# A change to a kernel

A Trainium2 kernel in raw Bass. Each change is traced through the code before it is run; then its result is given, and at the end why.

## The reference

~~~python
import numpy as np
import jax
import jax.numpy as jnp
def _softmax(x, axis=-1):
    return jax.nn.softmax(x, axis=axis)
def _gelu(x):
    return jax.nn.gelu(x, approximate=True)
def _silu(x):
    return jax.nn.silu(x)
def _sigmoid(x):
    return jax.nn.sigmoid(x)
def _layernorm(x, axis=-1, eps=1e-05):
    m = jnp.mean(x, axis=axis, keepdims=True)
    v = jnp.var(x, axis=axis, keepdims=True)
    return (x - m) / jnp.sqrt(v + eps)
def _scatter_add(tgt, idx, src, axis=0):
    return tgt.at[idx].add(src)
def _segment_sum(src, seg, n):
    return jax.ops.segment_sum(src, seg, n)
kernel_name = 'mk_gnn_resnorm_d1_gnn_r8_119b18'
def setup_inputs(seed: int=0):
    np.random.seed(seed)
    _w = jnp.asarray
    def _rec_inputs():
        import jax
        import jax.numpy as jnp
        _gk = jax.random.key(seed)
        x = -0.0003713 + 1 * jax.random.normal(jax.random.fold_in(_gk, 1), (12500, 128), jnp.float32)
        _s = jax.random.randint(jax.random.fold_in(_gk, 2), (100000,), 0, 12500, jnp.int32)
        _d = jax.random.randint(jax.random.fold_in(_gk, 3), (100000,), 0, 12500, jnp.int32)
        _loop = jnp.arange(12500, dtype=jnp.int32)
        src = jnp.concatenate([_s, _d, _loop])
        dst = jnp.concatenate([_d, _s, _loop])
        _o = jnp.argsort(dst, stable=True)
        src = src[_o]
        dst = dst[_o]
        edge_type_8 = jax.random.randint(jax.random.fold_in(_gk, 12), (212500,), 0, 8, jnp.int32)
        return (x, src, dst, edge_type_8)
    x, src, dst, edge_type_8 = _rec_inputs()
    def _L0_gnn_setup():
        import jax, jax.numpy as jnp
        import numpy as np
        N_NODES = 12500
        N_EDGES = 75000
        HID = 128
        N_ETYPES = 8
        key = jax.random.key(seed)
        ks = jax.random.split(key, 10)
        s = 1.0 / np.sqrt(HID)
        return {'h': jax.random.normal(ks[0], (N_NODES, HID), dtype=jnp.float32), 'edge_index': jax.random.randint(ks[1], (2, N_EDGES), 0, N_NODES, dtype=jnp.int64), 'edge_type': jax.random.randint(ks[2], (N_EDGES,), 0, N_ETYPES, dtype=jnp.int64), 'message_W': jax.random.uniform(ks[3], (N_ETYPES, HID, HID), jnp.float32, -s, s), 'message_b': jax.random.uniform(ks[4], (N_ETYPES, HID), jnp.float32, -s, s), 'gru_w_ih': jax.random.uniform(ks[5], (3 * HID, HID), jnp.float32, -s, s), 'gru_w_hh': jax.random.uniform(ks[6], (3 * HID, HID), jnp.float32, -s, s), 'gru_b_ih': jax.random.uniform(ks[7], (3 * HID,), jnp.float32, -s, s), 'gru_b_hh': jax.random.uniform(ks[8], (3 * HID,), jnp.float32, -s, s)}
    _L0_gnn_all = _L0_gnn_setup()
    _L0_gnn_in = {k: v for k, v in _L0_gnn_all.items() if k in ('message_W', 'message_b', 'gru_w_ih', 'gru_w_hh', 'gru_b_ih', 'gru_b_hh')}
    del _L0_gnn_all
    return {'x': x, 'src': src, 'dst': dst, 'edge_type_8': edge_type_8, 'L0_gnn_message_W': _L0_gnn_in['message_W'], 'L0_gnn_message_b': _L0_gnn_in['message_b'], 'L0_gnn_gru_w_ih': _L0_gnn_in['gru_w_ih'], 'L0_gnn_gru_w_hh': _L0_gnn_in['gru_w_hh'], 'L0_gnn_gru_b_ih': _L0_gnn_in['gru_b_ih'], 'L0_gnn_gru_b_hh': _L0_gnn_in['gru_b_hh']}
def reference(x, src, dst, edge_type_8, L0_gnn_message_W, L0_gnn_message_b, L0_gnn_gru_w_ih, L0_gnn_gru_w_hh, L0_gnn_gru_b_ih, L0_gnn_gru_b_hh):
    import jax
    import jax.numpy as jnp
    def _L0_gnn_ref(h, edge_index, edge_type, message_W, message_b, gru_w_ih, gru_w_hh, gru_b_ih, gru_b_hh):
        import jax, jax.numpy as jnp
        import numpy as np
        N_NODES = 12500
        N_EDGES = 75000
        HID = 128
        N_ETYPES = 8
        num_nodes = h.shape[0]
        src, dst = (edge_index[0], edge_index[1])
        all_msgs = jnp.einsum('nh,thd->ntd', h, message_W) + message_b
        msg = all_msgs[src, edge_type]
        messages = jax.ops.segment_sum(msg, dst, num_segments=num_nodes)
        gi = messages @ gru_w_ih.T + gru_b_ih
        gh = h @ gru_w_hh.T + gru_b_hh
        i_r, i_z, i_n = jnp.split(gi, 3, axis=-1)
        h_r, h_z, h_n = jnp.split(gh, 3, axis=-1)
        r = jax.nn.sigmoid(i_r + h_r)
        z = jax.nn.sigmoid(i_z + h_z)
        n = jnp.tanh(i_n + r * h_n)
        return (1.0 - z) * n + z * h
    edge_index = jnp.stack([src, dst])
    x = _layernorm(x + _L0_gnn_ref(x, edge_index, edge_type_8, L0_gnn_message_W, L0_gnn_message_b, L0_gnn_gru_w_ih, L0_gnn_gru_w_hh, L0_gnn_gru_b_ih, L0_gnn_gru_b_hh), axis=-1)
    return x
_drawn_inputs = setup_inputs
def setup_inputs(seed=0):
    import zlib
    import numpy as np
    out = dict(_drawn_inputs(seed))
    spreads = {}
    factors = {'L0_gnn_gru_b_ih': 4.308, 'L0_gnn_gru_b_hh': 5.666}
    for name, (base, spread) in spreads.items():
        noise = np.random.default_rng([zlib.crc32(name.encode()), seed]).standard_normal(out[name].shape)
        drawn = base * np.exp(spread * noise) if base else spread * noise
        out[name] = jnp.asarray(drawn.astype(out[name].dtype))
    for name, factor in factors.items():
        out[name] = (out[name] * factor).astype(out[name].dtype)
    return out
~~~

## The kernel

This version passes the check below. Parts that the changes do not touch are left out, as marked.

~~~python
from contextlib import ExitStack
import concourse.bass as bass
from concourse import mybir
P = 128
F32 = mybir.dt.float32
BF16 = mybir.dt.bfloat16
I32 = mybir.dt.int32
ALU = mybir.AluOpType
ACT = mybir.ActivationFunctionType
AX = mybir.AxisListType.X
EPS = 1e-5
NEWTON = 3
def gnn_kernel(nc, x, src, dst, etype, w_msg, b_msg, w_ih, w_hh, b_ih, b_hh, out):
    ds = bass.ds
    NODES, HID = x.shape
    EDGES = src.shape[0]
    TYPES = w_msg.shape[0]
    TILES = -(-EDGES // P)
    NODE_TILES = -(-NODES // P)
    ROUND = -(-TILES // NODE_TILES)
# ... lines 21 to 26 stand in the diff
    LAST_GROUPS = 2
    assert sum(GROUPS) == ROUND and LAST == GROUPS[0] + GROUPS[1] and HID == P
    BLOCKS = -(-TILES // P)
    FULL = EDGES // P - (BLOCKS - 1) * P
    REST = EDGES % P
    COLS = BLOCKS * P
# ... lines 33 to 39 left out
    PARTS = 3
    acc = nc.dram_tensor("message_rows", (ACC_ROWS, HID), F32, kind="Internal").ap()
    ctx = ExitStack()
    with ctx:
        def sb(name, shape, dt=F32):
            return ctx.enter_context(nc.sbuf_tensor(name, shape, dt))
        def pb(name):
            return ctx.enter_context(nc.psum_tensor(name, [P, 512], F32))
        def sem(name):
            return ctx.enter_context(nc.semaphore(name))
        dst_rows = sb("dst_rows", [P, BLOCKS, P], I32)
        src_rows = sb("src_rows", [P, BLOCKS, P], I32)
        type_rows = sb("type_rows", [P, BLOCKS, P], I32)
        src_f = sb("src_f", [P, BLOCKS, P])
        type_f = sb("type_f", [P, BLOCKS, P])
        rel_f = sb("rel_f", [P, BLOCKS, P])
# ... lines 56 to 61 stand in the diff
        round_dst = sb("round_dst", [NODE_TILES, ROUND], I32)
        round_off = sb("round_off", [NODE_TILES, ROUND])
        round_rise = sb("round_rise", [NODE_TILES, ROUND])
        bound = sb("bound", [1, NODE_TILES], I32)
# ... lines 66 to 68 left out
        bad = sb("bad", [P, 10])
        bad_sum = sb("bad_sum", [1, 1])
        fits = sb("fits", [1, 1], I32)
        ident = sb("ident", [P, P])
# ... lines 73 to 80 stand in the diff
        b_type = sb("b_type", [P, HID])
        b_wide = sb("b_wide", [P, TYPES * HID])
        w_ih_rows = sb("w_ih_rows", [P, 3, HID])
        w_hh_rows = sb("w_hh_rows", [P, 3, HID])
# ... lines 85 to 90 left out
        bias_part = [sb(f"bias_part{n}", [1, 512], BF16) for n in range(PARTS)]
        bias_parts = sb("bias_parts", [P, 512], BF16)
        rows012 = sb("rows012", [P, P], BF16)
# ... lines 94 to 137 stand in the diff
        g_types = sb("g_types", [P, TYPES])
        g_rows = sb("g_rows", [P, HID])
        g_rows_T = g_square[1]
        g_same = g_square[2]
        g_before = g_square[3]
# ... lines 143 to 145 left out
        g_row = sb("g_row", [P, 1], I32)
        g_msg = g_square[4]
# ... lines 148 to 157 stand in the diff
        src_in = sem("src_in")
        type_in = sem("type_in")
        weights_in = sem("weights_in")
        consts = sem("consts")
        zeroed = sem("zeroed")
# ... lines 163 to 168 left out
        bias_in = sem("bias_in")
        banks_zero = sem("banks_zero")
# ... lines 171 to 176 stand in the diff
        turned_copied = sem("turned_copied")
        bad_ready = sem("bad_ready")
# ... lines 179 to 188 stand in the diff
        onehot_ready = [sem(f"onehot_ready{c}") for c in range(3)]
# ... lines 190 to 195 stand in the diff
        x_in = sem("x_in")
        last_x_in = sem("last_x_in")
# ... lines 198 to 234 left out
        TURNS = [(a, b0, min(4, BLOCKS - b0)) for a in range(3) for b0 in range(0, BLOCKS, 4)]
        PAIR = (NODE_TILES - 2, NODE_TILES - 1)
        assert LAG == len(PAIR)
        N_FILLED = 5
        N_CONSTS = 6
        N_ZEROED = 5
        def load_flag(engine):
            engine.wait_ge(fits_ready, 1)
            return nc.values_load(fits[0:1, 0:1], engines=[engine.engine], min_val=0, max_val=1,
                                  skip_runtime_bounds_check_because="it is a product of comparisons")
        def groups_of(last):
            return range(LAST_GROUPS if last else 3)
        def of(j):
            return int(isinstance(j, int) and j == NODE_TILES - 1)
        def since(r, first):
            return not isinstance(r, int) or r >= first
# ... lines 251 to 261 left out
        def wait_used(engine, semaphore, count):
            if not (isinstance(count, int) and count == 0):
                engine.wait_ge(semaphore, count)
        @block.sync
        def _(sp):
# ... lines 267 to 274 left out
            sp.dma_start(src_rows[:, 0, :], src[0:P * P].rearrange("(p e) -> p e", e=P)).then_inc(src0_in, 16)
            sp.dma_start(dst_rows[:, 0, :], dst[0:P * P].rearrange("(p e) -> p e", e=P)).then_inc(dst_in, 16)
            sp.wait_ge(filled, N_FILLED)
            load_rows(dst_rows, dst, dst_in)
            load_rows(src_rows, src, src_in)
            sp.dma_start(type_rows[:, 0, :], etype[0:P * P].rearrange("(p e) -> p e", e=P)).then_inc(type_in, 16)
            load_rows(type_rows, etype, type_in)
            sp.wait_ge(zeroed, N_ZEROED)
            sp.dma_start(w_ih_rows[:, :, :], w_ih.rearrange("(a p) h -> p a h", p=P)).then_inc(weights_in, 16)
            sp.dma_start(w_hh_rows[:, :, :], w_hh.rearrange("(a p) h -> p a h", p=P)).then_inc(weights_in, 16)
            sp.dma_start(w_type[:, :, :], w_msg.rearrange("t h d -> h t d")).then_inc(weights_in, 16)
            sp.dma_start(b_type[0:TYPES, :], b_msg).then_inc(weights_in, 16)
            sp.dma_start(b_wide[0:1, :], b_msg.rearrange("(o t) d -> o (t d)", o=1)).then_inc(weights_in, 16)
            sp.dma_start(bi_row[0:1, :], b_ih.rearrange("(o n) -> o n", o=1)).then_inc(weights_in, 16)
            sp.dma_start(bh_row[0:1, :], b_hh.rearrange("(o n) -> o n", o=1)).then_inc(weights_in, 16)
            def load_x(j, n=P, own=False):
                wait_used(sp, x_kept, 0 if own else j)
                sp.dma_start(x_next[own][0:n, :], x[ds(j * P, n), :]).then_inc(last_x_in if own else x_in, 16)
            def store_out(j, n=P, own=False):
                sp.wait_ge(out_ready, j + 1)
                sp.dma_start(out[ds(j * P, n), :], out_tile[own][0:n, :]).then_inc(out_stored, 16)
            def node_tiles(own):
                load_x(0)
                sp.wait_ge(bias_split, 1)
                for n in range(PARTS):
                    sp.dma_start(bias_parts[n:n + 1, :], bias_part[n][0:1, :]).then_inc(bias_in, 16)
                with sp.Fori(0, NODE_TILES - 3) as j:
                    load_x(j + 1)
# ... lines 303 to 309 stand in the diff
                    load_x(NODE_TILES - 1, NODE_LAST, own)
                store_out(NODE_TILES - 2)
                store_out(NODE_TILES - 1, NODE_LAST, own)
                sp.wait_ge(out_stored, 16 * NODE_TILES)
            flag = load_flag(sp)
            with sp.If(flag):
                node_tiles(own=True)
            with sp.Else():
                sp.wait_ge(g_added, 16 * (TILES + 1))
                def load_acc(j):
                    wait_used(sp, g_acc_copied, j)
                    sp.dma_start(g_acc[:, :], acc[ds(j * P, P), :]).then_inc(g_acc_in, 16)
                each_node_tile(sp, load_acc)
                node_tiles(own=False)
        @block.gpsimd
# ... lines 325 to 331 stand in the diff
            pool.wait_ge(consts, 5)
            nc.gpsimd.affine_select(out=ident[:], in_=ident[:], compare_op=ALU.not_equal, fill=1.0, base=0,
                                    pattern=[[-1, P]], channel_multiplier=1)
            nc.gpsimd.affine_select(out=earlier[:], in_=ones[:], compare_op=ALU.is_gt, fill=0.0, base=0,
                                    pattern=[[-1, P]], channel_multiplier=1).then_inc(consts, 1)
            def gather_group(due, c):
                pool.wait_ge(idx_ready[c], due)
                for k in range(START[c], START[c] + GROUPS[c]):
# ... lines 340 to 342 left out
                    ).then_inc(gathered[k], 16)
# ... lines 344 to 373 left out
        def _(act):
            act.wait_ge(src0_in, 16)
            nc.scalar.activation(src_f[:, 0, :], src_rows[:, 0, :], ACT.Copy).then_inc(src0_f_ready, 1)
            act.wait_ge(src0_turned, 1)
            for c in range(3):
                nc.scalar.activation(idx[:, START[c]:START[c] + GROUPS[c]], xt[0][:, START[c]:START[c] + GROUPS[c]],
                                     ACT.Copy).then_inc(idx_ready[c], 1)
# ... lines 381 to 392 left out
            nc.scalar.activation(src_f[:, 1:BLOCKS, :], src_rows[:, 1:BLOCKS, :], ACT.Copy).then_inc(src_f_ready, 1)
            def next_indices(r, c):
# ... lines 395 to 411 stand in the diff
                    act.wait_ge(turned, n + 1)
                    nc.scalar.activation((src_T, rel_T, type_T)[a][:, b0 * P:(b0 + nb) * P],
                                         agg[n % 3][:, 0:nb * P], ACT.Copy).then_inc(turned_copied, 1)
            per_index = len(TURNS) // 3
# ... lines 416 to 447 stand in the diff
                if not s:
                    wait_used(act, gates_ready, j)
                nc.scalar.activation(x_T[s][:, :], xt[s][:, 0:P], ACT.Copy).then_inc(xt_copied, 1)
                act.wait_ge(*nodes_added)
                nc.scalar.activation(messages[s][:, :], messages_T[:, ds(j * P, P)], ACT.Copy).then_inc(messages_copied, 1)
            def keep_x(j):
                wait_used(act, out_ready, j)
                nc.scalar.activation(x_tile[0][:, :], x_next[0][:, :], ACT.Copy).then_inc(x_kept, 1)
            def finish_rz(j):
                s = of(j)
                act.wait_ge(gates_ready, j + 1)
                nc.scalar.activation(rz[s][:, :], gates[s][:, 0:2 * HID], ACT.Sigmoid).then_inc(rz_ready, 1)
            def finish_n(j):
                s = of(j)
                act.wait_ge(pre_ready, j + 1)
                nc.scalar.activation(t_n[s][:, :], t_pre[s][:, :], ACT.Tanh).then_inc(n_ready, 1)
            def finish(j, nodes_added):
                finish_copies(j, nodes_added)
                keep_x(j)
                finish_rz(j)
                finish_n(j)
# ... lines 469 to 502 stand in the diff
                for j in PAIR:
                    finish_copies(j, (added, NODE_TILES))
                keep_x(PAIR[0])
# ... lines 506 to 509 left out
            with act.Else():
                for n in range(4):
                    nb = min(4, BLOCKS - 4 * n)
                    act.wait_ge(g_turned, n + 1)
                    nc.scalar.activation(g_dst_T[:, n * 512:n * 512 + nb * P], agg[n % 3][:, 0:nb * P],
                                         ACT.Copy).then_inc(g_turned_copied, 1)
                with act.Fori(0, TILES) as i:
                    act.wait_ge(g_xt_ready, i + 1)
                    nc.scalar.activation(g_rows_T[:, :], agg[0][:, 0:P], ACT.Copy).then_inc(g_xt_copied, 1)
                    act.wait_ge(g_sum_ready, i + 1)
                    nc.scalar.activation(g_sum[:, :], msg[:, 0:HID], ACT.Copy).then_inc(g_sum_copied, 1)
                with act.Fori(0, NODE_TILES) as j:
                    act.wait_ge(g_acc_turned, j + 1)
                    nc.scalar.activation(messages_T[:, ds(j * P, P)], agg[0][:, 0:P], ACT.Copy).then_inc(g_acc_copied, 1)
                each_node_tile(act, lambda j: finish(j, (g_acc_copied, NODE_TILES)))
        @block.vector
        def _(dve):
            steps = [0]
            def step(ins):
                steps[0] += 1
                ins.then_inc(prep, 1)
                dve.wait_ge(prep, steps[0])
            nc.vector.memset(zeros_f[:], 0.0).then_inc(zeroed, 1)
# ... lines 533 to 539 left out
            nc.vector.memset(bias_parts[:], 0.0).then_inc(zeroed, 1)
            for c in range(3):
                last = nc.vector.memset(type_mask[c][:], 0.0)
            last.then_inc(zeroed, 1)
            step(nc.vector.memset(row0[:], 0.0))
            nc.vector.memset(row0[0:1, :], 1.0).then_inc(zeroed, 1)
            step(nc.vector.memset(rows012[:], 0.0))
            nc.vector.memset(rows012[0:PARTS, :], 1.0).then_inc(zeroed, 1)
            step(nc.vector.memset(extremes[:], 0.0))
            nc.vector.memset(messages_T[:, LOTS[1]:LOTS[2]], 0.0).then_inc(messages_zero, 1)
            def check_spans():
                dve.wait_ge(dst_in, 64)
                nc.vector.tensor_tensor(rel_f[:, :, :], dst_rows[:, :, :],
                                        dst_rows[:, :, 0:1].broadcast_to([P, BLOCKS, P]), ALU.subtract).then_inc(rel_ready, 1)
                dve.wait_ge(rel_ready, 1)
                b = BLOCKS - 1
                for a, op in enumerate((ALU.max, ALU.min)):
# ... lines 557 to 559 left out
                    last = nc.vector.tensor_reduce(extremes[0:FULL, 3 * a + 2:3 * a + 3], rel_f[0:FULL, b, REST:P], AX, op)
# ... lines 561 to 563 left out
            def check_tiles():
                dve.wait_ge(first_in, 4 * 16)
                dve.wait_ge(consts, N_CONSTS)
# ... lines 567 to 575 left out
                nc.vector.tensor_reduce(extremes[0:NODE_TILES, 6:7], round_off[:, :], AX, ALU.max)
                nc.vector.tensor_reduce(extremes[0:NODE_TILES, 7:8], round_rise[:, 0:ROUND - 1], AX, ALU.min)
                nc.vector.tensor_reduce(extremes[0:1, 8:9], seam[0:1, 0:NODE_TILES - 1], AX, ALU.min)
                step(nc.vector.tensor_reduce(extremes[0:1, 9:10], ahead[0:1, :], AX, ALU.min))
                nc.vector.tensor_scalar(bad[:, 6:7], extremes[:, 6:7], float(WINDOW - SPAN), None, ALU.is_gt)
# ... lines 581 to 587 stand in the diff
                off = offset[0:1, :].rearrange("p (i k) -> p i k", k=ROUND)
                for a, n in zip(START, GROUPS):
                    last = nc.vector.tensor_tensor(off[:, :, a:a + n], first[:, :, a:a + n],
                                                   first[:, :, a:a + 1].broadcast_to([1, NODE_TILES, n]), ALU.subtract)
                last.then_inc(offset_ready, 1)
            def zero_last_lot():
                nc.vector.memset(messages_T[:, LOTS[3]:LOTS[4]], 0.0).then_inc(messages_zero, 1)
            def split_bias():
# ... lines 596 to 601 left out
                nc.vector.tensor_tensor(gate_bias[0:1, 0:2 * HID], bi_row[0:1, 0:2 * HID], bh_row[0:1, 0:2 * HID], ALU.add)
                nc.vector.tensor_copy(gate_bias[0:1, 2 * HID:3 * HID], bi_row[0:1, 2 * HID:GATE])
                bias_step(nc.vector.tensor_copy(gate_bias[0:1, 3 * HID:4 * HID], bh_row[0:1, 2 * HID:GATE]))
                bias_step(nc.vector.tensor_copy(bias_part[0][0:1, :], gate_bias[0:1, :]))
                bias_step(nc.vector.tensor_tensor(bias_rest[0:1, :], gate_bias[0:1, :], bias_part[0][0:1, :], ALU.subtract))
# ... lines 607 to 647 stand in the diff
                                        skip_runtime_bounds_check_because="a dst of a real edge")
                         for c in range(groups)]
                dve.wait_ge(applied, r + 1)
                for c, node in enumerate(nodes):
                    ins = nc.vector.tensor_tensor(messages_T[:, ds(node, WINDOW)], messages_T[:, ds(node, WINDOW)],
# ... lines 653 to 656 left out
                ins.then_inc(added, 1)
# ... lines 658 to 680 left out
            def finish_pre(*js):
                for j in js:
                    s = of(j)
                    dve.wait_ge(rz_ready, j + 1)
                    nc.vector.tensor_tensor(t_rh[s][:, :], rz[s][:, 0:HID], gates[s][:, 3 * HID:4 * HID],
                                            ALU.mult).then_inc(rh_ready, 1)
                for j in js:
                    s = of(j)
                    dve.wait_ge(rh_ready, j + 1)
                    nc.vector.tensor_tensor(t_pre[s][:, :], t_rh[s][:, :], gates[s][:, 2 * HID:3 * HID],
                                            ALU.add).then_inc(pre_ready, 1)
            def finish_out(*js):
                for j in js:
                    s = of(j)
                    dve.wait_ge(n_ready, j + 1)
                    nc.vector.tensor_tensor(t_d[s][:, :], x_tile[s][:, :], t_n[s][:, :], ALU.subtract).then_inc(d_ready, 1)
                for j in js:
                    s = of(j)
                    dve.wait_ge(d_ready, j + 1)
                    nc.vector.tensor_tensor(t_zd[s][:, :], t_d[s][:, :], rz[s][:, HID:2 * HID], ALU.mult).then_inc(zd_ready, 1)
                for j in js:
                    s = of(j)
                    dve.wait_ge(zd_ready, j + 1)
                    nc.vector.tensor_tensor(t_h[s][:, :], t_zd[s][:, :], t_n[s][:, :], ALU.add).then_inc(h_ready, 1)
                for j in js:
                    s = of(j)
                    dve.wait_ge(h_ready, j + 1)
                    nc.vector.tensor_tensor(t_y[s][:, :], t_h[s][:, :], x_tile[s][:, :], ALU.add).then_inc(y_ready, 1)
                for j in js:
                    s = of(j)
                    dve.wait_ge(y_ready, j + 1)
                    nc.vector.bn_stats(stats[s][:, :], t_y[s][:, :]).then_inc(stats_ready, 1)
                for j in js:
# ... lines 714 to 716 left out
                    nc.vector.bn_aggr(mean_var[s][:, :], stats[s][:, :]).then_inc(mv_ready, 1)
                dve.wait_ge(mv_ready, js[-1] + 1)
                inverse_root(js)
                for j in js:
# ... lines 721 to 724 left out
                    nc.vector.tensor_scalar(out_tile[s][:, :], t_y[s][:, :], mean_var[s][:, 0:1], rstd[s][:, 0:1],
                                            ALU.subtract, ALU.mult).then_inc(out_ready, 1)
            def finish(j):
                finish_pre(j)
                finish_out(j)
            def round_(r, last):
# ... lines 731 to 761 stand in the diff
                each_round(dve, round_)
                finish_pre(NODE_TILES - LAG - 1)
                add_messages(NODE_TILES - 1, LAST_GROUPS)
                finish_out(NODE_TILES - LAG - 1)
                finish_pre(*PAIR)
                finish_out(*PAIR)
            with dve.Else():
                dve.wait_ge(turned_copied, len(TURNS))
# ... lines 770 to 774 left out
                with dve.Fori(0, TILES) as i:
# ... lines 776 to 781 left out
                    nc.vector.tensor_copy(g_idx[:, :], src_T[:, ds(i, 1)]).then_inc(g_idx_ready, 1)
                    g(nc.vector.tensor_copy(g_col[:, :], g_dst_T[:, ds(i, 1)]))
                    nc.vector.tensor_copy(g_wide[:, :], g_col[:, 0:1].broadcast_to([P, P])).then_inc(g_wide_ready, 1)
# ... lines 785 to 791 left out
                    g(nc.vector.tensor_tensor(g_rise[:, :], g_col[:, :], spare_f[:, :], ALU.subtract))
                    nc.vector.scalar_tensor_tensor(out=g_row[:, :], in0=g_rise[:, :], scalar=g_first[:, 0:1],
                                                   in1=spare_f[:, :], op0=ALU.mult, op1=ALU.add)
# ... lines 795 to 801 stand in the diff
                        if t < TYPES - 1:
                            g(ins)
# ... lines 804 to 809 left out
        def _(pe):
            pe.wait_ge(consts, N_CONSTS)
            pe.wait_ge(src0_f_ready, 1)
            nc.tensor.transpose(xt[0][:, 0:P], src_f[:, 0, :], ident[:, :]).then_inc(src0_turned, 1)
            for n, (a, b0, nb) in enumerate(TURNS):
                if n >= 3:
                    pe.wait_ge(turned_copied, n - 2)
                pe.wait_ge((src_f_ready, rel_ready, type_f_ready)[a], 1)
                for b in range(nb):
                    last = nc.tensor.transpose(agg[n % 3][:, b * P:(b + 1) * P],
                                               (src_f, rel_f, type_f)[a][:, b0 + b, :], ident[:, :])
# ... lines 821 to 827 stand in the diff
                    last = nc.tensor.transpose(bank[:, a * P:(a + 1) * P], w[:, a, :], ident[:, :])
                last.then_inc(turned, 1)
            pe.wait_ge(turned_copied, len(TURNS) + 2)
            pe.wait_ge(zeroed, N_ZEROED)
# ... lines 832 to 838 stand in the diff
                if isinstance(r, int) and r == 0:
# ... lines 840 to 862 stand in the diff
                                 start=True, stop=False)
                for t in range(TYPES):
                    last = nc.tensor.matmul(out_cols, w_type[:, t, :], sums[:, t, 0:groups, :].rearrange("p c n -> p (c n)"),
                                            start=False, stop=t == TYPES - 1)
                last.then_inc(applied, 1)
            def turn_x(j):
# ... lines 869 to 874 left out
                nc.tensor.transpose(xt[s][:, 0:P], x_next[s][:, :], ident[:, :]).then_inc(xt_ready, 1)
            def make_gates(j):
# ... lines 877 to 879 left out
                if isinstance(j, int) and j == 0:
                    pe.wait_ge(bias_in, PARTS * 16)
# ... lines 882 to 887 left out
                nc.tensor.matmul(out_cols[:, 0:GATE], messages[s][:, :], w_ih_T[:, :], start=False, stop=True).then_inc(gates_ready, 1)
# ... lines 889 to 910 left out
            with pe.Else():
                pe.wait_ge(g_dst_f, 1)
                for n in range(4):
                    if n == 3:
                        pe.wait_ge(g_turned_copied, 1)
                    for b in range(4 * n, min(4 * n + 4, BLOCKS)):
                        last = nc.tensor.transpose(agg[n % 3][:, (b % 4) * P:(b % 4 + 1) * P], rel_f[:, b, :], ident[:, :])
                    last.then_inc(g_turned, 1)
                pe.wait_ge(g_turned_copied, 4)
                with pe.Fori(0, TILES) as i:
                    pe.wait_ge(g_wide_ready, i + 1)
                    nc.tensor.transpose(agg[1][:, 0:P], g_wide[:, :], ident[:, :])
# ... lines 923 to 929 stand in the diff
                                                w_type[:, 4 * h:4 * h + 4, :].rearrange("p t d -> p (t d)"),
                                                start=False, stop=True)
                    last.then_inc(g_prod_ready, 1)
                    pe.wait_ge(g_msg_ready, i + 1)
                    nc.tensor.matmul(msg[:, 0:HID], g_same[:, :], g_msg[:, :], start=True, stop=True).then_inc(g_sum_ready, 1)
                def turn_acc(j):
                    pe.wait_ge(g_acc_in, (j + 1) * 16)
                    wait_used(pe, g_acc_copied, j)
                    nc.tensor.transpose(agg[0][:, 0:P], g_acc[:, :], ident[:, :]).then_inc(g_acc_turned, 1)
# ... lines 939 to 958 left out
~~~

## The check

Each version is built for the chip and then run in the instruction-level simulator with its race detector on. The run must end, and the outputs must be finite and agree with the reference within bounds. A version can fail by a data race, a semaphore race, a deadlock, NaN or inf, wrong values, a read of memory that it has not written, or a refusal by the build. The simulator fills memory that was never written with NaN and refuses most reads of bytes that still belong to an earlier tile.

## Change 1, to the kernel above

~~~diff
--- before.py
+++ after.py
@@ -21,6 +21,7 @@
     GROUPS = (6, 6, 5)
     START = (0, 6, 12)
     SPAN = 16
+    CODES = SPAN * TYPES
     WINDOW = 64
     LAG = 2
     LAST = TILES - (NODE_TILES - 1) * ROUND
@@ -56,6 +57,7 @@
         src_T = sb("src_T", [P, COLS])
         type_T = sb("type_T", [P, COLS])
         rel_T = sb("rel_T", [P, COLS])
+        code_T = sb("code_T", [P, COLS])
         ROW = NODE_TILES * ROUND
         first_dst = sb("first_dst", [1, ROW], I32)
         offset = sb("offset", [1, ROW], I32)
@@ -73,8 +75,8 @@
         ones = sb("ones", [P, P])
         row0 = sb("row0", [P, P])
         earlier = sb("earlier", [P, P])
-        iota_i = sb("iota_i", [P, SPAN], I32)
-        iota_f = sb("iota_f", [P, SPAN])
+        iota_i = sb("iota_i", [P, CODES], I32)
+        iota_f = sb("iota_f", [P, CODES])
         spare_i = sb("spare_i", [P, 1], I32)
         spare_f = sb("spare_f", [P, 1])
         w_type = sb("w_type", [P, TYPES, HID])
@@ -94,44 +96,36 @@
         zeros_f = sb("zeros_f", [P, 512])
         idx = sb("idx", [P, ROUND], I32)
         rows = sb("rows", [P, ROUND, HID])
-        rest = [sb(f"rest{c}", [P, n, HID]) for c, n in enumerate(GROUPS)]
-        parts = [sb(f"parts{c}", [P, n, PARTS, HID], BF16) for c, n in enumerate(GROUPS)]
         node_mask = [sb(f"node_mask{c}", [P, n, SPAN], BF16) for c, n in enumerate(GROUPS)]
         type_mask = [sb(f"type_mask{c}", [P, n, P], BF16) for c, n in enumerate(GROUPS)]
-        onehot = [sb(f"onehot{c}", [P, n, SPAN, TYPES], BF16) for c, n in enumerate(GROUPS)]
+        onehot = [sb(f"onehot{c}", [P, n, CODES]) for c, n in enumerate(GROUPS)]
         sums = sb("sums", [P, TYPES, 3, WINDOW])
         counts = sb("counts", [P, 3, WINDOW])
         messages_T = sb("messages_T", [P, ACC_ROWS])
-        def squares(tile, n):
-            return [tile[:, k * P:(k + 1) * P] for k in range(n)]
-        free = (squares(rows[:, START[2]:, :].rearrange("p n d -> p (n d)"), GROUPS[2])
-                + squares(rest[2][:, :, :].rearrange("p n d -> p (n d)"), GROUPS[2])
-                + squares(parts[2][:, :, :, :].rearrange("p n a d -> p (n a d)").bitcast(F32), 3))
-        x_next = [sb("x_next", [P, HID]), free[0]]
-        x_tile = [sb("x_tile", [P, HID]), free[0]]
-        x_T = [sb("x_T", [P, P]), free[1]]
-        messages = [sb("messages", [P, P]), free[2]]
-        out_tile = [sb("out_tile", [P, HID]), free[3]]
-        t_y = [sb("t_y", [P, HID]), free[4]]
-        rz = [sb("rz", [P, 2 * HID]), rest[2][:, 0:2, :].rearrange("p n d -> p (n d)")]
-        t_rh = [sb("t_rh", [P, HID]), free[7]]
-        t_pre = [sb("t_pre", [P, HID]), free[8]]
-        t_n = [sb("t_n", [P, HID]), free[9]]
-        t_d = [sb("t_d", [P, HID]), free[10]]
-        t_zd = [sb("t_zd", [P, HID]), free[11]]
-        t_h = [sb("t_h", [P, HID]), free[12]]
-        def two(name, cols, dt=F32):
+        def pair(name, cols, dt=F32):
             return [sb(f"{name}{s}", [P, cols], dt) for s in range(2)]
-        stats = two("stats", nc.vector.BN_STATS_DIM)
-        mean_var = two("mean_var", nc.vector.BN_AGGR_DIM)
-        var_eps = two("var_eps", 1)
-        half_bits = two("half_bits", 1, I32)
-        root_a = two("root_a", 1)
-        root_b = two("root_b", 1)
-        rstd = two("rstd", 1)
+        x_next = pair("x_next", HID)
+        x_tile = pair("x_tile", HID)
+        x_T = pair("x_T", P)
+        messages = pair("messages", P)
+        out_tile = pair("out_tile", HID)
+        t_y = pair("t_y", HID)
+        rz = pair("rz", 2 * HID)
+        t_rh = pair("t_rh", HID)
+        t_pre = pair("t_pre", HID)
+        t_n = pair("t_n", HID)
+        t_d = pair("t_d", HID)
+        t_zd = pair("t_zd", HID)
+        t_h = pair("t_h", HID)
+        stats = pair("stats", nc.vector.BN_STATS_DIM)
+        mean_var = pair("mean_var", nc.vector.BN_AGGR_DIM)
+        var_eps = pair("var_eps", 1)
+        half_bits = pair("half_bits", 1, I32)
+        root_a = pair("root_a", 1)
+        root_b = pair("root_b", 1)
+        rstd = pair("rstd", 1)
         g_dst_T = src_f[:, :, :].rearrange("p b e -> p (b e)")
-        g_square = [onehot[c][:, :, :, :].rearrange("p n s t -> p (n s t)").bitcast(F32)[:, k * P:(k + 1) * P]
-                    for c in range(2) for k in range(3)]
+        g_square = [onehot[0][:, k, :] for k in range(GROUPS[0])]
         g_idx = sb("g_idx", [P, 1], I32)
         g_col = sb("g_col", [P, 1])
         g_wide = g_square[0]
@@ -148,10 +142,11 @@
         g_sum = g_square[5]
         g_acc = sb("g_acc", [P, HID])
         agg = [pb(f"agg{c}") for c in range(3)]
-        cnt = [pb(f"cnt{c}") for c in range(2)]
+        cnt = pb("cnt")
+        codes = pb("codes")
         msg = pb("msg")
         gates = [pb("gates"), agg[2]]
-        xt = [pb("xt"), cnt[1]]
+        xt = [pb("xt"), cnt]
         filled = sem("filled")
         dst_in = sem("dst_in")
         first_in = sem("first_in")
@@ -171,6 +166,8 @@
         messages_zero = sem("messages_zero")
         offset_ready = sem("offset_ready")
         rel_ready = sem("rel_ready")
+        codes_ready = sem("codes_ready")
+        code_T_ready = sem("code_T_ready")
         src_f_ready = sem("src_f_ready")
         type_f_ready = sem("type_f_ready")
         turned = sem("turned")
@@ -179,10 +176,6 @@
         bad_summed = sem("bad_summed")
         fits_ready = sem("fits_ready")
         gathered = [sem(f"gathered{k}") for k in range(ROUND)]
-        hi_ready = [sem(f"hi_ready{c}") for c in range(3)]
-        rest_ready = [sem(f"rest_ready{c}") for c in range(3)]
-        mid_ready = [sem(f"mid_ready{c}") for c in range(3)]
-        lo_ready = [sem(f"lo_ready{c}") for c in range(3)]
         idx_ready = [sem(f"idx_ready{c}") for c in range(3)]
         node_mask_ready = [sem(f"node_mask_ready{c}") for c in range(3)]
         type_mask_ready = [sem(f"type_mask_ready{c}") for c in range(3)]
@@ -190,6 +183,8 @@
         tiles_done = [sem(f"tiles_done{c}") for c in range(3)]
         sums_read = [sem(f"sums_read{c}") for c in range(3)]
         sums_copied = [sem(f"sums_copied{c}") for c in range(3)]
+        counts_read = sem("counts_read")
+        counts_copied = sem("counts_copied")
         applied = sem("applied")
         window_added = [sem(f"window_added{c}") for c in range(2)]
         added = sem("added")
@@ -303,7 +298,6 @@
                     store_out(j)
                 load_x(NODE_TILES - 2)
                 if own:
-                    sp.wait_ge(rest_ready[2], NODE_TILES - 1)
                     load_x(NODE_TILES - 1, NODE_LAST, own)
                 store_out(NODE_TILES - 3)
                 if not own:
@@ -325,7 +319,7 @@
         def _(pool):
             nc.gpsimd.memset(ident[:], 0.0).then_inc(consts, 1)
             nc.gpsimd.memset(ones[:], 1.0).then_inc(consts, 1)
-            nc.gpsimd.iota(iota_i[:], pattern=[[1, SPAN]], base=0, channel_multiplier=0).then_inc(consts, 1)
+            nc.gpsimd.iota(iota_i[:], pattern=[[1, CODES]], base=0, channel_multiplier=0).then_inc(consts, 1)
             nc.gpsimd.iota(bound[:], pattern=[[P, NODE_TILES]], base=-P * (LAG - 1),
                            channel_multiplier=0).then_inc(consts, 1)
             nc.gpsimd.iota(spare_i[:], pattern=[[0, 1]], base=NODES, channel_multiplier=1).then_inc(consts, 1)
@@ -395,17 +389,6 @@
                 a = r * ROUND + START[c]
                 nc.scalar.activation(idx[:, START[c]:START[c] + GROUPS[c]], src_T[:, ds(a, GROUPS[c])],
                                      ACT.Copy).then_inc(idx_ready[c], 1)
-            def hi_part(r, c):
-                for k in range(START[c], START[c] + GROUPS[c]):
-                    act.wait_ge(gathered[k], (r + 1) * 16)
-                wait_used(act, tiles_done[c], r)
-                nc.scalar.activation(parts[c][:, :, 0, :], rows[:, START[c]:START[c] + GROUPS[c], :],
-                                     ACT.Copy).then_inc(hi_ready[c], 1)
-            def mid_part(r, c, more):
-                act.wait_ge(rest_ready[c], r + 1)
-                nc.scalar.activation(parts[c][:, :, 1, :], rest[c][:, :, :], ACT.Copy).then_inc(mid_ready[c], 1)
-                if more:
-                    next_indices(r + 1, c)
             def copy_turned(first, last):
                 for n in range(first, last):
                     a, b0, nb = TURNS[n]
@@ -416,32 +399,30 @@
             copy_turned(0, per_index)
             act.wait_ge(type_in, 64)
             nc.scalar.activation(type_f[:, :, :], type_rows[:, :, :], ACT.Copy).then_inc(type_f_ready, 1)
-            hi_part(0, 0)
-            copy_turned(per_index, per_index + 2)
-            act.wait_ge(turned_copied, 1)
-            mid_part(0, 0, True)
-            copy_turned(per_index + 2, len(TURNS))
-            hi_part(0, 1)
+            copy_turned(per_index, len(TURNS))
             act.wait_ge(turned, len(TURNS) + 2)
             nc.scalar.activation(w_ih_T[:, :], gates[0][:, 0:GATE], ACT.Copy).then_inc(turned_copied, 1)
             nc.scalar.activation(w_hh_T[:, :], msg[:, 0:GATE], ACT.Copy).then_inc(turned_copied, 1)
-            mid_part(0, 1, True)
-            hi_part(0, 2)
             act.wait_ge(zeroed, 1)
             nc.scalar.activation(messages_T[:, LOTS[2]:LOTS[3]].rearrange("p (n w) -> p n w", w=P),
                                  zeros_f[:, 0:P].unsqueeze(1).broadcast_to([P, (LOTS[3] - LOTS[2]) // P, P]),
                                  ACT.Copy).then_inc(messages_zero, 1)
-            def zero_banks(c):
-                nc.scalar.activation(agg[c][:, :], zeros_f[:, :], ACT.Copy)
-                return nc.scalar.activation(cnt[c % 2][:, 0:WINDOW], zeros_f[:, 0:WINDOW], ACT.Copy)
+            def zero_sums(c):
+                return nc.scalar.activation(agg[c][:, :], zeros_f[:, :], ACT.Copy)
+            def zero_counts():
+                return nc.scalar.activation(cnt[:, 0:3 * WINDOW], zeros_f[:, 0:3 * WINDOW], ACT.Copy)
             def copy_sums(r, c):
                 act.wait_ge(tiles_done[c], r + 1)
                 wait_used(act, applied, r)
                 nc.scalar.activation(sums[:, :, c, :],
-                                     agg[c][:, :].rearrange("p (n t) -> p t n", t=TYPES), ACT.Copy)
-                nc.scalar.activation(counts[:, c, :], cnt[c % 2][:, 0:WINDOW], ACT.Copy).then_inc(sums_read[c], 1)
+                                     agg[c][:, :].rearrange("p (n t) -> p t n", t=TYPES), ACT.Copy).then_inc(sums_read[c], 1)
                 act.wait_ge(sums_read[c], r + 1)
-                zero_banks(c).then_inc(sums_copied[c], 1)
+                zero_sums(c).then_inc(sums_copied[c], 1)
+            def copy_counts(r):
+                nc.scalar.activation(counts[:, :, :], cnt[:, 0:3 * WINDOW].rearrange("p (c n) -> p c n", c=3),
+                                     ACT.Copy).then_inc(counts_read, 1)
+                act.wait_ge(counts_read, r + 1)
+                zero_counts().then_inc(counts_copied, 1)
             def finish_copies(j, nodes_added):
                 s = of(j)
                 act.wait_ge(xt_ready, j + 1)
@@ -469,34 +450,24 @@
             def round_(r, last):
                 def more(c):
                     return not last and (c < LAST_GROUPS or not isinstance(r, int) or r + 1 < NODE_TILES - 1)
-                if since(r, 1):
-                    hi_part(r, 0)
-                    copy_sums(r - 1, 2)
-                    mid_part(r, 0, more(0))
-                    hi_part(r, 1)
-                    if since(r, LAG + 1):
+                for c in groups_of(last):
+                    copy_sums(r, c)
+                    if more(c):
+                        next_indices(r + 1, c)
+                    if c == 0 and since(r, LAG + 1):
                         finish_rz(r - LAG - 1)
-                    mid_part(r, 1, more(1))
-                else:
-                    mid_part(r, 2, more(2))
-                if since(r, LAG + 1):
-                    finish_n(r - LAG - 1)
-                copy_sums(r, 0)
-                if since(r, 1) and not last:
-                    hi_part(r, 2)
-                copy_sums(r, 1)
-                if since(r, LAG):
-                    finish_copies(r - LAG, (added, r))
-                if since(r, 1) and not last:
-                    mid_part(r, 2, more(2))
-                if since(r, LAG):
-                    keep_x(r - LAG)
+                    if c == 1 and since(r, LAG + 1):
+                        finish_n(r - LAG - 1)
+                    if c == 1 and since(r, LAG):
+                        finish_copies(r - LAG, (added, r))
+                        keep_x(r - LAG)
+                copy_counts(r)
             flag = load_flag(act)
             with act.If(flag):
                 act.wait_ge(turned_copied, len(TURNS))
-                zero_banks(0)
-                zero_banks(1)
-                nc.scalar.activation(agg[2][:, :], zeros_f[:, :], ACT.Copy).then_inc(banks_zero, 1)
+                for c in range(3):
+                    zero_sums(c)
+                zero_counts().then_inc(banks_zero, 1)
                 each_round(act, round_)
                 finish_rz(NODE_TILES - LAG - 1)
                 finish_n(NODE_TILES - LAG - 1)
@@ -581,7 +552,7 @@
                 nc.vector.tensor_scalar(bad[:, 7:10], extremes[:, 7:10], 0.0, None, ALU.is_lt).then_inc(bad_ready, 1)
             def decide():
                 dve.wait_ge(bad_summed, 1)
-                step(nc.vector.tensor_reduce(bad_sum[0:1, 0:1], cnt[0][0:1, 0:10], AX, ALU.add))
+                step(nc.vector.tensor_reduce(bad_sum[0:1, 0:1], cnt[0:1, 0:10], AX, ALU.add))
                 nc.vector.tensor_scalar(fits[0:1, 0:1], bad_sum[0:1, 0:1], 0.5, None, ALU.is_lt).then_inc(fits_ready, 1)
             def make_offsets():
                 first = first_dst[0:1, :].rearrange("p (i k) -> p i k", k=ROUND)
@@ -607,41 +578,27 @@
                 bias_step(nc.vector.tensor_copy(bias_part[1][0:1, :], bias_rest[0:1, :]))
                 nc.vector.tensor_tensor(bias_part[2][0:1, :], bias_rest[0:1, :], bias_part[1][0:1, :],
                                         ALU.subtract).then_inc(bias_split, 1)
-            def rest_part(r, c):
-                dve.wait_ge(hi_ready[c], r + 1)
-                wait_used(dve, lo_ready[c], r)
-                nc.vector.tensor_tensor(rest[c][:, :, :], rows[:, START[c]:START[c] + GROUPS[c], :],
-                                        parts[c][:, :, 0, :], ALU.subtract).then_inc(rest_ready[c], 1)
-            def lo_part(r, c):
-                dve.wait_ge(mid_ready[c], r + 1)
-                nc.vector.tensor_tensor(parts[c][:, :, 2, :], rest[c][:, :, :],
-                                        parts[c][:, :, 1, :], ALU.subtract).then_inc(lo_ready[c], 1)
             check_spans()
             check_tiles()
             decide()
-            rest_part(0, 0)
             make_offsets()
             nc.vector.tensor_copy(iota_f[:, :], iota_i[:, :])
             step(nc.vector.tensor_copy(spare_f[:, :], spare_i[:, :]))
-            lo_part(0, 0)
-            rest_part(0, 1)
-            lo_part(0, 1)
+            nc.vector.tensor_copy(codes[:, 0:CODES], iota_f[:, :]).then_inc(codes_ready, 1)
             def masks(r, c):
                 n, a = GROUPS[c], r * ROUND + START[c]
                 wait_used(dve, tiles_done[c], r)
                 nc.vector.tensor_tensor(
                     node_mask[c][:, :, :], rel_T[:, ds(a, n)].unsqueeze(2).broadcast_to([P, n, SPAN]),
-                    iota_f[:, :].unsqueeze(1).broadcast_to([P, n, SPAN]), ALU.is_equal).then_inc(node_mask_ready[c], 1)
+                    codes[:, 0:SPAN].unsqueeze(1).broadcast_to([P, n, SPAN]), ALU.is_equal).then_inc(node_mask_ready[c], 1)
                 nc.vector.tensor_tensor(
                     type_mask[c][:, :, 0:TYPES], type_T[:, ds(a, n)].unsqueeze(2).broadcast_to([P, n, TYPES]),
-                    iota_f[:, 0:TYPES].unsqueeze(1).broadcast_to([P, n, TYPES]),
+                    codes[:, 0:TYPES].unsqueeze(1).broadcast_to([P, n, TYPES]),
                     ALU.is_equal).then_inc(type_mask_ready[c], 1)
-                dve.wait_ge(node_mask_ready[c], r + 1)
-                dve.wait_ge(type_mask_ready[c], r + 1)
                 nc.vector.tensor_tensor(
-                    onehot[c][:, :, :, :], node_mask[c][:, :, :].unsqueeze(3).broadcast_to([P, n, SPAN, TYPES]),
-                    type_mask[c][:, :, 0:TYPES].unsqueeze(2).broadcast_to([P, n, SPAN, TYPES]),
-                    ALU.mult).then_inc(onehot_ready[c], 1)
+                    onehot[c][:, :, :], code_T[:, ds(a, n)].unsqueeze(2).broadcast_to([P, n, CODES]),
+                    codes[:, 0:CODES].unsqueeze(1).broadcast_to([P, n, CODES]),
+                    ALU.is_equal).then_inc(onehot_ready[c], 1)
             def add_messages(r, groups=3):
                 nodes = [nc.values_load(first_dst[0:1, ds(r * ROUND + START[c], 1)], engines=[dve.engine],
                                         min_val=0, max_val=NODES - 1,
@@ -731,31 +688,27 @@
                 if not since(r, 1):
                     masks(r + 1, 0)
                     return
-                rest_part(r, 0)
                 masks(r, 1)
-                lo_part(r, 0)
-                rest_part(r, 1)
                 if since(r, LAG + 1):
                     finish_pre(r - LAG - 1)
                 if not last:
                     masks(r, 2)
-                lo_part(r, 1)
                 add_messages(r - 1)
                 if since(r, LAG + 1):
                     finish_out(r - LAG - 1)
                 if not last:
-                    rest_part(r, 2)
                     masks(r + 1, 0)
-                    lo_part(r, 2)
                 if not since(r, 2):
                     split_bias()
             flag = load_flag(dve)
             with dve.If(flag):
                 dve.wait_ge(turned_copied, len(TURNS))
+                nc.vector.scalar_tensor_tensor(out=code_T[:, :], in0=rel_T[:, :], scalar=float(TYPES), in1=type_T[:, :],
+                                               op0=ALU.mult, op1=ALU.add).then_inc(code_T_ready, 1)
+                dve.wait_ge(code_T_ready, 1)
+                dve.wait_ge(codes_ready, 1)
                 masks(0, 0)
-                rest_part(0, 2)
                 masks(0, 1)
-                lo_part(0, 2)
                 masks(0, 2)
                 zero_last_lot()
                 dve.wait_ge(messages_zero, N_MESSAGES_ZERO)
@@ -795,7 +748,7 @@
                     dve.wait_ge(g_prod_ready, i + 1)
                     g(nc.vector.tensor_scalar(g_msg[:, :], agg[2][:, 0:HID], g_types[:, 0:1], None, ALU.mult))
                     for t in range(1, TYPES):
-                        bank = agg[2] if t < 4 else cnt[0]
+                        bank = agg[2] if t < 4 else cnt
                         ins = nc.vector.scalar_tensor_tensor(
                             out=g_msg[:, :], in0=bank[:, t % 4 * HID:(t % 4 + 1) * HID], scalar=g_types[:, t:t + 1],
                             in1=g_msg[:, :], op0=ALU.mult, op1=ALU.add)
@@ -821,7 +774,7 @@
                 last.then_inc(turned, 1)
                 if n == 3:
                     pe.wait_ge(bad_ready, 1)
-                    nc.tensor.matmul(cnt[0][:, 0:10], ones[:, :], bad[:, :], start=True, stop=True).then_inc(bad_summed, 1)
+                    nc.tensor.matmul(cnt[:, 0:10], ones[:, :], bad[:, :], start=True, stop=True).then_inc(bad_summed, 1)
             pe.wait_ge(weights_in, 7 * 16)
             for bank, w in ((gates[0], w_ih_rows), (msg, w_hh_rows)):
                 for a in range(3):
@@ -832,7 +785,6 @@
             pe.wait_ge(offset_ready, 1)
             def sum_tiles(r, c):
                 n, a = GROUPS[c], r * ROUND + START[c]
-                counts_bank = cnt[c % 2]
                 _, offs = nc.values_load_multi_w_load_instructions(
                     offset[0:1, ds(a, n)], engines=[pe.engine], min_val=0, max_val=WINDOW - SPAN,
                     skip_runtime_bounds_check_because="checked on the chip before this path is taken")
@@ -840,23 +792,21 @@
                     pe.wait_ge(banks_zero, 1)
                 else:
                     pe.wait_ge(sums_copied[c], r)
-                    if c == 0:
-                        pe.wait_ge(sums_copied[2], r)
-                if c == 2:
-                    pe.wait_ge(sums_copied[0], r + 1)
+                    pe.wait_ge(counts_copied, r)
+                pe.wait_ge(node_mask_ready[c], r + 1)
+                pe.wait_ge(type_mask_ready[c], r + 1)
+                for k in range(n):
+                    nc.tensor.matmul(cnt[:, ds(offs[k] + c * WINDOW, SPAN)], type_mask[c][:, k, :], node_mask[c][:, k, :],
+                                     start=False, stop=True, skip_group_check=True)
                 pe.wait_ge(onehot_ready[c], r + 1)
-                pe.wait_ge(lo_ready[c], r + 1)
                 for k in range(n):
-                    nc.tensor.matmul(counts_bank[:, ds(offs[k], SPAN)], type_mask[c][:, k, :], node_mask[c][:, k, :],
-                                     start=False, stop=True, skip_group_check=True)
-                    for part in range(PARTS):
-                        last = nc.tensor.matmul(agg[c][:, ds(offs[k] * TYPES, SPAN * TYPES)],
-                                                parts[c][:, k, part, :],
-                                                onehot[c][:, k, :, :].rearrange("p n t -> p (n t)"),
-                                                start=False, stop=True, skip_group_check=True)
+                    pe.wait_ge(gathered[START[c] + k], (r + 1) * 16)
+                    last = nc.tensor.matmul(agg[c][:, ds(offs[k] * TYPES, CODES)], rows[:, START[c] + k, :],
+                                            onehot[c][:, k, :], start=False, stop=True, skip_group_check=True)
                 last.then_inc(tiles_done[c], 1)
             def apply_weights(r, groups=3):
                 pe.wait_ge(sums_copied[groups - 1], r + 1)
+                pe.wait_ge(counts_copied, r + 1)
                 wait_used(pe, added, r)
                 out_cols = msg[:, 0:groups * WINDOW]
                 nc.tensor.matmul(out_cols, b_type[:, :], counts[:, 0:groups, :].rearrange("p c n -> p (c n)"),
@@ -923,7 +873,7 @@
                     pe.wait_ge(g_gathered, (i + 1) * 16)
                     nc.tensor.transpose(agg[0][:, 0:P], g_rows[:, :], ident[:, :]).then_inc(g_xt_ready, 1)
                     pe.wait_ge(g_xt_copied, i + 1)
-                    for h, bank in enumerate((agg[2], cnt[0])):
+                    for h, bank in enumerate((agg[2], cnt)):
                         cols = slice(h * 4 * HID, (h + 1) * 4 * HID)
                         nc.tensor.matmul(bank[:, :], row0[:, :], b_wide[:, cols], start=True, stop=False)
                         last = nc.tensor.matmul(bank[:, :], g_rows_T[:, :],
~~~

### Trace

1. Hunks in diff order.
   - `CODES = 16*8 = 128`; `code_T` [P, 1664]; `iota_i`/`iota_f` widen to 128.
   - `rest`, `parts` go; `onehot` becomes F32 [P, n, 128]; the second copies (`x_next[1]` etc.) become own tiles; `g_square` moves to `onehot[0]`.
   - PSUM: `cnt` is one bank, `codes` is new, `xt[1]` is `cnt`.
   - Semaphores: `codes_ready`, `code_T_ready`, `counts_read`, `counts_copied` arrive; `hi/rest/mid/lo_ready` leave.
   - SP drops the `rest_ready[2]` wait; the Pool iota widens.
   - ACT loses the split parts and gains `copy_counts`; round order changes.
   - DVE writes `codes` and `code_T`; `masks` compares codes.
   - PE writes counts into thirds of `cnt`, and sums with fp32 `rows`.

2. Constants. 212500 edges give `TILES` 1661, `NODE_TILES` 98, `ROUND` 17, `LAST` 12, `BLOCKS` 13, `COLS` 1664, 12 turns. PSUM is agg 3 + cnt + codes + msg + gates + xt = 8 banks, which fits. SBUF per partition: removed 8704 + 13056 = 21760 bytes. Added: onehot 4352, code_T 6656, iotas 896, second copies 7168, in all 19072. The total shrinks.

3. Who writes `codes`? `iota_f` is copied after `consts` reached 6 in `check_tiles`; `step(... spare_f ...)` waits for a later instruction of the same strict-FIFO engine, then `tensor_copy(codes[:, 0:CODES], iota_f)` increments `codes_ready`, awaited before `masks`. The write is fp32 into PSUM, legal for VectorE. Each mask has one PSUM tensor input (`codes`) and one SBUF input; the Trainium skill's PSUM page allows at most one from PSUM. Only VectorE touches that bank, so no collision.

4. Who writes `code_T`? After `turned_copied` 12, all of `rel_T` and `type_T` are copied; `scalar_tensor_tensor` writes 8*rel + type, awaited through `code_T_ready`. Exact in fp32. Can codes alias? In-range rel 0..15 and type 0..7 give unique 0..127. Tile 1660 holds 20 real edges and 108 filler edges; their fill values are in left-out lines. A filler dst far from the tile's first node gives a code outside 0..127; a filler excluded by its type alone could alias. The printed lines show no such filler, so this stays a small risk.

5. `onehot` no longer waits for the two masks, but no longer reads them. PE waits for `node_mask_ready`, `type_mask_ready` and `onehot_ready` at r + 1. Overwrite: `masks(r, c)` waits `tiles_done[c]` >= r, set by the last matmul of group c in round r-1, which is behind the count matmuls. TensorE matmuls complete in program order, so this covers all three tiles.

6. `rows`: PE waits `gathered[START[c]+k]` >= (r+1)*16, full increments. Refill: `next_indices(r+1, c)` follows `copy_sums(r, c)`, which waited for `tiles_done[c]` r + 1. So gather r + 1 cannot start while the matmuls read, nor can its increments meet the wait of round r. The idx write likewise follows the old gather. Round 0's indices come from the start of ACT; round 1's now come in `round_(0)`. A round 2 trip is the same; `more` stops group 2 before round 97.

7. `cnt` in rounds. Columns: offs <= 48, plus c*64, plus 16 gives at most 192, the width that `zero_counts` clears. ACT reads `cnt` after `copy_sums` for every group, hence after `tiles_done` of all of them; last round, groups 0 and 1. PE in round r waits `counts_copied` >= r: r = 1 needs 1, r = 97 needs 97. The `counts` tile is overwritten only after `applied` >= r was met in `copy_sums`. `apply_weights` waits `counts_copied` r + 1. Neat on all trips.

8. Accumulation. The bad-count matmul has start=True on cols 0:10 of `cnt`; ACT then zeros the 192 columns after `fits_ready`. With data 0, accumulate and overwrite agree, as the Trainium skill's PSUM page says. `agg` is the same.

9. Deadlock? Middle round r = 50: ACT `copy_sums(50,0)` needs `applied` 50 and `onehot[0]`, made in DVE round 49. `finish_rz(47)` feeds `finish_pre(47)`, which precedes `masks(50,2)`; ACT does not need group 2 before. `copy_sums(50,1)` needs only `masks(50,1)`, issued earlier. `finish_n(47)` precedes `finish_copies(48, (added, 50))`, met by `add_messages(49)`; `keep_x(48)` needs `finish_out(47)`, which needs `n_ready`, already given. Then group 2. PE placement is left out, but the old `sum_tiles(r,2)` waited on `sums_copied[0]` r + 1, which needs `applied` r, so apply r-1 must precede it. No cycle is seen.

10. Removed waits. `rest_ready[2]` guarded an aliased buffer; `x_next[1]` is now its own tile. Overwrite of `rz` by `finish_rz(r-3)`: `keep_x(r-3)` in round r-1 waited for `out_ready` r-3, so `finish_out(r-4)` had read it. ACT's early copies still wait `turned` n + 1, and no step of them needs a gather.

11. `xt[1]` = `cnt`: node tile 97 is transposed into the counts bank. It must follow ACT's read and clear in round 97. `apply_weights(97, 2)` holds PE at `counts_copied` 98, so a transpose issued behind it is safe. If the left-out lines issue `turn_x(97)` earlier, on `sums_copied[1]` alone, that would not cover `copy_counts(97)`, which ACT issues later. The position and waits of `turn_x` are not printed.

12. Fallback path: `g_square` has six 128-column fp32 squares in `onehot[0]`, used only there, and `cnt` replaces `cnt[0]` throughout the printed lines.

13. Weighing: no certain fault. The riskiest new access is the write of `cnt` by round r + 1 against ACT's read, closed by `pe.wait_ge(counts_copied, r)`; the tail transpose into `cnt` is the remaining possibility, as a race. A pass is the forecast.

Verdict before the run: it passes the check (chance of passing: 77 in 100).

### Result

The version produced NaN or inf.

~~~text
NonfiniteError: cnt has 5632 nan elements, 34.375%
~~~

## Why change 1 failed

Another version passed the same check. Against the failing version:

~~~diff
--- before.py
+++ after.py
@@ -105,7 +105,7 @@
         def pair(name, cols, dt=F32):
             return [sb(f"{name}{s}", [P, cols], dt) for s in range(2)]
         x_next = pair("x_next", HID)
-        x_tile = pair("x_tile", HID)
+        x_tile = [sb("x_tile0", [P, HID]), x_next[1]]
         x_T = pair("x_T", P)
         messages = pair("messages", P)
         out_tile = pair("out_tile", HID)
@@ -232,7 +232,7 @@
         assert LAG == len(PAIR)
         N_FILLED = 5
         N_CONSTS = 6
-        N_ZEROED = 5
+        N_ZEROED = 6
         def load_flag(engine):
             engine.wait_ge(fits_ready, 1)
             return nc.values_load(fits[0:1, 0:1], engines=[engine.engine], min_val=0, max_val=1,
@@ -517,6 +517,7 @@
             step(nc.vector.memset(rows012[:], 0.0))
             nc.vector.memset(rows012[0:PARTS, :], 1.0).then_inc(zeroed, 1)
             step(nc.vector.memset(extremes[:], 0.0))
+            nc.vector.memset(x_next[1][:, :], 0.0).then_inc(zeroed, 1)
             nc.vector.memset(messages_T[:, LOTS[1]:LOTS[2]], 0.0).then_inc(messages_zero, 1)
             def check_spans():
                 dve.wait_ge(dst_in, 64)
~~~

The message names `cnt`, and `xt = [pb("xt"), cnt]` makes `cnt` the target of `nc.tensor.transpose(xt[s][:, 0:P], x_next[s][:, :], ident[:, :])` for the last node tile. That tile has 12500 − 97·128 = 84 nodes, and `load_x(NODE_TILES - 1, NODE_LAST, own)` writes only `x_next[own][0:n, :]`. Partitions 84 to 127 of the new `x_next = pair("x_next", HID)` have no printed writer, so they hold the simulator's NaN. The transpose turns 44 rows into 44 columns: 44·128 = 5632 of 128·128 = 16384, which is 34.375%. The message names no instruction, but these numbers fit exactly.

The passing kernel had `x_next[1]` as `free[0]`, a square of `rows[:, START[2]:, :]` that gathers had filled with finite rows; the removed `rest_ready[2]` wait ordered its reuse.

The repair's `memset(x_next[1][:, :], 0.0)` writes the tail, and `N_ZEROED = 6` makes SP wait for it before the load. That fully removes the unwritten read. On a chip these rows likely stay in output partitions that `out_tile[own][0:n, :]` never stores (not run), so for this read only the checker objects. The deciding rule is the check's own: memory never written holds NaN.

The trace in hindsight. Step 10 went wrong: "`x_next[1]` is now its own tile" was taken as closing the removed wait. Nobody asked who writes all 128 partitions, although `x_next[own][0:n, :]` with n = 84 against a full `x_next[s][:, :]` transpose showed it. Step 11 looked at that very transpose for order only, and left a race as the remaining possibility; no run shows that race.

Step 2 counted the second copies as bytes without naming writers. It thereby missed a second fault: `x_tile[1]` used to share `free[0]` with `x_next[1]`, while the only printed writer, `keep_x`, writes `x_tile[0]`. As `pair("x_tile", HID)`, the second tile has no printed writer, yet `finish_out` reads `x_tile[s]` for rows that are stored. The repair aliases it to `x_next[1]` again, so the passing version lacks this fault. It would likely spoil the last 84 output rows on a chip (not run). The byte sums and semaphore counts of the trace recount correctly.

To carry over. When a change gives an aliased buffer its own storage, list the writers of every partition that is read under the new name: the old alias may have supplied the padding rows of a partial last tile, or the whole value.
